# A change to a kernel

A Trainium2 kernel in raw Bass. Each change is traced through the code before it is run; then its result is given, and at the end why.

## The inputs

From the reference program:

~~~python
kernel_name = 'mk_gnn_preln_d2_gnn_r8_20d13c'
~~~

The reference program's inputs, by name, type and shape:

~~~text
x: float32 [1250, 512]
src: int32 [20000]
dst: int32 [20000]
L0_gnn_norm1_g: float32 [512]
L0_gnn_norm1_b: float32 [512]
L0_gnn_norm2_g: float32 [512]
L0_gnn_norm2_b: float32 [512]
L0_gnn_W_conv: float32 [512, 512]
L0_gnn_b_conv: float32 [512]
L0_gnn_Wq: float32 [512, 512]
L0_gnn_Wk: float32 [512, 512]
L0_gnn_Wv: float32 [512, 512]
L0_gnn_Wo: float32 [512, 512]
L0_gnn_proj: float32 [256, 64]
L1_gnn_eps: float32 []
L1_gnn_W1: float32 [512, 1024]
L1_gnn_b1: float32 [1024]
L1_gnn_g1: float32 [1024]
L1_gnn_be1: float32 [1024]
L1_gnn_W2: float32 [1024, 512]
L1_gnn_b2: float32 [512]
L1_gnn_g2: float32 [512]
L1_gnn_be2: float32 [512]
~~~

## The kernel

This version passes the check below. Parts that the changes do not touch are left out, as marked.

~~~python
from contextlib import ExitStack
import concourse.bass as bass
from concourse import mybir
F32 = mybir.dt.float32
F32R = mybir.dt.float32r
F16 = mybir.dt.float16
F8 = mybir.dt.float8e4
I32 = mybir.dt.int32
U8 = mybir.dt.uint8
ALU = mybir.AluOpType
ACT = mybir.ActivationFunctionType
AX = mybir.AxisListType
P = 128
KIB = 1024
N, D, HID, E = 1250, 512, 1024, 20000
HEADS, DH, M, MAXN = 8, 64, 256, 256
LN_EPS = BN_EPS = 1e-5
KEPS = 1e-6
T = 10
L = N // T
FB = D // P
HB = HID // P
CH = 125
NCH = E // CH
G = 8
Q = 4
W = 50
NW = N // W
HW = W // 2
NH = 2 * NW
HALF = T * HW
CODES = 2 * HALF
BIG = 16
CHUNK_ORDER = (0, 2, 1, 3, 5, 4, 6, 7)
FIRST_HALF, SECOND_HALF = 5, 2
CHUNK_COLS = [(0 if j < FIRST_HALF else HALF, CODES if j >= SECOND_HALF else HALF) for j in range(G)]
COLS = [(0, 450), (450, 400), (850, 400)]
NC = len(COLS)
Y_TILES = [(0, 1), (1, 2), (2, 4), (4, 6), (6, 8), (8, 10)]
Y_PIECES = [(a * L, b * L) for a, b in Y_TILES]
Y_OF = [next(j for j, (a, b) in enumerate(Y_TILES) if a <= i < b) for i in range(T)]
WIN_SHIFT, WIN_MUL = 17, 5243
TILE_SHIFT, TILE_MUL = 17, 1049
assert all(d * WIN_MUL >> WIN_SHIFT == d // HW and d * TILE_MUL >> TILE_SHIFT == d // L for d in range(N))
assert NCH == 160 and L * T == N and W * NW == N and CODES <= 512 and BIG * CH <= 2048
PARAMS = [("n1g", FB), ("n1b", FB), ("n2g", FB), ("n2b", FB), ("bc", FB),
          ("b1", HB), ("g1", HB), ("be1", HB), ("b2", FB), ("g2", FB), ("be2", FB)]
NPAR = sum(n for _, n in PARAMS)
# ... lines 49 to 51 left out
SLOTS = [s.split() for s in (
# ... lines 53 to 56 left out
SQ_AT, SPLIT_AT, H_AT = 2, 6, 6
LONE_FROM = 8
COUNT_BANK = [t % 2 if t < LONE_FROM else 0 for t in range(NW)]
COUNT_PREV = [max((u for u in range(t) if COUNT_BANK[u] == COUNT_BANK[t]), default=None) for t in range(NW)]
LAST_IN_1 = max(t for t in range(NW) if COUNT_BANK[t])
assert len(SLOTS) == NW + 1
LAST = "A31 D2 A02 A12 A22 A32".split()
A1_FIRST = [(f, c) for f in (0, 1) for c in range(NC)]
A1_REST = [(f, c) for c in range(NC) for f in (2, 3)]
PAIR_BANKS = {f"UK{g}": (2, 3) for g in range(4)} | {f"{u}{g}": (4, 5) for g in range(4) for u in ("UQ", "QT")}
LONE_BANKS = {name: bank for bank, names in enumerate((
# ... lines 68 to 71 left out
LAST_BANKS = (6, 0, 1, 2, 3, 7)
assert len(LAST_BANKS) == len(LAST)
def plan_banks():
    place, used = {}, [0] * 8
    def take(name, bank):
        place[name] = (bank, used[bank])
        used[bank] += 1
    take("codes", 2)
    take("ranges", 3)
    for slot in SLOTS:
        for name in slot:
            if name in PAIR_BANKS:
                for bank in PAIR_BANKS[name]:
                    take(f"{name}.{bank % 2}", bank)
            elif name in LONE_BANKS:
                take(name, LONE_BANKS[name])
    for name, bank in zip(LAST, LAST_BANKS):
        take(name, bank)
    for n, (f, c) in enumerate(A1_FIRST):
        take(f"B{f}{c}", n)
    take("x0", 6)
    take("x1", 7)
    for i in range(T):
        if i >= 2:
            take(f"x{i}", 6)
        take(f"g{i}", 7)
    for n, (f, c) in enumerate(A1_REST):
        take(f"B{f}{c}", n)
    n = 6
    for b in range(HB):
        for c in range(NC):
            take(f"Z{b}{c}", n % 8)
            n += 1
    n = 0
    for f in range(FB):
        for c in range(NC):
            take(f"U{f}{c}", n % 6)
            n += 1
        for j in range(3):
            take(f"out{f}{j}", 6 + (3 * f + j) % 2)
    take("spare", 0)
    return place
PLACE = plan_banks()
W1_AT = (3, 7)
RAW = [name for slot in SLOTS for name in slot if name[0] == "A"]
OUT_TILES = [(0, 4), (4, 8), (8, 10)]
class Own:
    def __init__(self, eng, sem):
        self.eng, self.sem, self.n = eng, sem, 0
    def mark(self, ins):
        self.n += 1
        ins.then_inc(self.sem, 1)
        return self.n
    def after(self, n):
        self.eng.wait_ge(self.sem, n)
    def step(self, ins):
        self.after(self.mark(ins))
def gnn_kernel(nc, x, src, dst, params, eps, w_conv, wq, wk, wv, wo, proj, w1, w2, out):
    with ExitStack() as ctx:
        sems = {}
        def sem(name):
            if name not in sems:
                sems[name] = ctx.enter_context(nc.semaphore(name))
            return sems[name]
        def place(name, shape, dt, kib):
            pad = nc.sbuf_tensor(name + "_at", [P, int(kib * KIB)], U8)
            pad.__enter__()
            it = nc.sbuf_tensor(name, shape, dt)
            t = it.__enter__()
            it.__exit__(None, None, None)
            pad.__exit__(None, None, None)
            return t
# ... lines 144 to 176 left out
        mv_f = place("mv_f", [P, HB, 2], F32, 86.84375)
        mv_row = place("mv_row", [L, T, 2], F32, 86.90625)
        bn_tmp = place("bn_tmp", [P, 2, HB], F32, 87)
        bn_s = place("bn_s", [P, HB], F32, 87.09375)
        bn_t = place("bn_t", [P, HB], F32, 87.125)
# ... lines 182 to 192 left out
        AT = place("AT", [L, T, N], F16, 8)
# ... lines 194 to 199 left out
        S = place("S", [CH, 2, P, G], F16, 128.5)
# ... lines 201 to 208 left out
        HR = T
        hring = place("hring", [L, HR, D], F32, 182.25)
        x_in = [place(f"x_in{n}", [L, 2, D], F32, at) for n, at in enumerate((45, 49, 53, 57, 61))]
        def x_tile(i):
            return x_in[i // 2][:, i % 2, :]
# ... lines 214 to 239 left out
        x1 = place("x1", [L, T, D], F32, 154)
# ... lines 241 to 251 left out
        ur = place("ur", [P, 2, N], F32, 138)
        orr = place("orr", [P, 2, N], F32, 174)
        banks = [ctx.enter_context(nc.psum_tensor(f"bank{i}", [P, 512], F32)) for i in range(8)]
        full = [sem(f"full{i}") for i in range(8)]
        free = [sem(f"free{i}") for i in range(8)]
        def open_group(eng, name):
            bank, turn = PLACE[name]
            if turn:
                eng.wait_ge(free[bank], turn)
            return banks[bank]
        def close_group(ins, name):
            ins.then_inc(full[PLACE[name][0]], 1)
        def read_group(eng, name):
            bank, turn = PLACE[name]
            eng.wait_ge(full[bank], turn + 1)
            return banks[bank]
        def free_group(ins, name):
            ins.then_inc(free[PLACE[name][0]], 1)
        def counts_of(t):
            return banks[COUNT_BANK[t]][0:L, 0:CODES].rearrange("p (h a b) -> p h a b", h=2, a=T)
        def at_of(A, t):
            return A[:, :, t * W:(t + 1) * W].rearrange("p a (h b) -> p h a b", h=2)
        def heads_of(name):
            g = int(name[2])
            return 2 * g, 2 * g + 1
        def pcol(name, k=0, n=1):
            return par[:, PAR0[name] + k:PAR0[name] + k + n]
        x_t = x.rearrange("(t l) d -> t l d", l=L)
        out_t = out.rearrange("(t l) d -> l t d", l=L)
        dst_t, src_t = (a.rearrange("(c e) -> c e", e=CH) for a in (dst, src))
        def w_t(w):
            return w.rearrange("(k p) n -> p k n", p=P)
        ROWS = (slice(0, 112), slice(112, L))
        def load_x(eng, pair):
            i = 2 * pair
            for r in ROWS:
                eng.dma_start(x_in[pair][r], x_t[i:i + 2].rearrange("t l d -> l t d")[r])\
                   .then_inc(sem(f"d_x{pair}"), 16)
        NCONST = 16
        block = ctx.enter_context(nc.Block())
        @block.sync
        def _(sp):
            for a, d in enumerate((dst_t, src_t)):
                sp.dma_start(edge[:, a, 0, :], d[0:P, :]).then_inc(sem("d_edge"), 16)
            sp.wait_ge(sem("s_epad"), 1)
            for a, d in enumerate((dst_t, src_t)):
                sp.dma_start(edge[0:NCH - P, a, 1, :], d[P:NCH, :]).then_inc(sem("d_edge"), 16)
            load_x(sp, 0)
            load_x(sp, 1)
            sp.dma_start(wB[:], w_t(wk)).then_inc(sem("d_wB"), 16)
            load_x(sp, 2)
            sp.dma_start(wA[:], w_t(wq)).then_inc(sem("d_wA"), 16)
            load_x(sp, 3)
            load_x(sp, 4)
            sp.dma_start(wC[:], w_t(w_conv)).then_inc(sem("d_wC"), 16)
            sp.wait_ge(full[PLACE["K1"][0]], PLACE["K1"][1] + 1)
            sp.dma_start(wB[:], w_t(wv)).then_inc(sem("d_wB"), 16)
            sp.wait_ge(full[PLACE["Q1"][0]], PLACE["Q1"][1] + 1)
            sp.dma_start(wA[:], w_t(wo)).then_inc(sem("d_wA"), 16)
            sp.wait_ge(full[PLACE["WO1"][0]], PLACE["WO1"][1] + 1)
            for half in range(2):
                for r in ROWS:
                    sp.dma_start(x1[r, 5 * half:5 * half + 5, :], x_t[5 * half:5 * half + 5].rearrange("t l d -> l t d")[r])\
                      .then_inc(sem(f"d_x1{half}"), 16)
            sp.dma_start(w1_s[:], w_t(w1)[:, 0:2, :]).then_inc(sem("d_w1"), 16)
            sp.wait_ge(sem("s_w1"), 1)
            sp.dma_start(w1_s[:], w_t(w1)[:, 2:4, :]).then_inc(sem("d_w1"), 16)
            sp.wait_ge(sem("s_w1"), 2)
            for f in range(FB):
                if f == 1:
                    sp.wait_ge(sem("s_x1h"), T)
                    sp.wait_ge(sem("s_hlb"), T)
                    sp.wait_ge(full[PLACE["g9"][0]], PLACE["g9"][1] + 1)
                if f == 2:
                    sp.wait_ge(full[PLACE["Z72"][0]], PLACE["Z72"][1] + 1)
                sp.dma_start(w2_s[f][:], w_t(w2)[:, :, f * P:(f + 1) * P]).then_inc(sem(f"d_w2{f}"), 16)
            for f in range(FB):
                for j, (t0, t1) in enumerate(OUT_TILES):
                    sp.wait_ge(sem("s_out"), 3 * f + j + 1)
                    for r in ROWS:
                        sp.dma_start(out_t[r, t0:t1, f * P:(f + 1) * P], x1[r, t0:t1, f * P:(f + 1) * P])\
                          .then_inc(sem("d_out"), 16)
            sp.wait_ge(sem("d_out"), 16 * FB * len(OUT_TILES) * len(ROWS))
        @block.gpsimd
        def _(pool):
            own = Own(pool, sem("own_pool"))
            pool.memset(edge[:, :, 1, :], 0).then_inc(sem("s_epad"), 1)
            c = sem("s_const")
            own.step(pool.memset(ident[:], 0.0))
            pool.affine_select(out=ident[:], in_=ident[:], compare_op=ALU.not_equal, fill=1.0, base=0,
                               pattern=[[-1, P]], channel_multiplier=1).then_inc(c, 1)
            pool.iota(win_of_lane[:], [[0, 1]], base=0, channel_multiplier=1,
# ... lines 344 to 367 left out
            pool.memset(ATlo_all[:].bitcast(I32), 0).then_inc(sem("s_atlo0"), 1)
            def row_scales(i, n, done):
                s, b = ln_s[:, i:i + n], ln_b[:, i:i + n]
                own.step(pool.tensor_tensor(s, ln_tmp[:, 0, i:i + n], minus_half[0:L, 0:n], ALU.pow))
                pool.tensor_tensor(b, ln_tmp[:, 1, i:i + n], s, ALU.mult).then_inc(done, 1)
            def inverse_root(k, done):
                pool.tensor_tensor(bn_tmp[:, 1, k:k + 1], var_eps[:, k:k + 1], minus_half[:, 0:1], ALU.pow).then_inc(done, 1)
            def batch_scales(k, n, g, b, done):
                s, t = bn_s[:, k:k + n], bn_t[:, k:k + n]
                own.step(pool.tensor_tensor(bn_tmp[:, 1, k:k + n], var_eps[:, k:k + n], minus_half[:, 0:n], ALU.pow))
                own.step(pool.tensor_tensor(s, bn_tmp[:, 1, k:k + n], g, ALU.mult))
                own.step(pool.tensor_tensor(bn_tmp[:, 0, k:k + n], mv_f[:, k:k + n, 0], s, ALU.mult))
                pool.tensor_tensor(t, b, bn_tmp[:, 0, k:k + n], ALU.subtract).then_inc(done, 1)
            for pair in range(T // 2):
                pool.wait_ge(sem("s_mv"), pair + 1)
# ... lines 383 to 393 left out
            def add_rows(i):
                pool.wait_ge(sem("s_hb"), i + 1)
                pool.wait_ge(sem("s_hhb"), i + 1)
                pool.tensor_tensor(x1[:, i, :], x1[:, i, :], hring1[:, i % 3, :], ALU.add).then_inc(sem("s_x1h"), 1)
            for i in range(T):
                pool.wait_ge(sem("s_mvb"), i + 1)
# ... lines 400 to 405 left out
            def low_agg1(order):
                nonlocal n
                for f, ci in order:
                    c0, w = COLS[ci]
                    pool.wait_ge(sem("s_agh1"), n + 1)
                    pool.tensor_tensor(agg_lo[:, f, c0:c0 + w], aggf[:, n % 4, 0:w],
                                       agg_hi[:, f, c0:c0 + w].bitcast(F32), ALU.subtract)\
                        .then_inc(sem("s_agl1"), 1)
                    n += 1
            low_agg1(A1_FIRST)
            low_agg1(A1_REST)
            def low_z(b):
                pool.wait_ge(sem("s_ah"), b + 1)
                pool.tensor_tensor(a_lo[:, b, :], zr[:, b % 2, :], a_hi[:, b, :].bitcast(F32), ALU.subtract)\
                    .then_inc(sem("s_al"), 1)
# ... lines 421 to 427 left out
                batch_scales(f, 1, pcol("g2", f), pcol("be2", f), sem("s_bnu"))
            pool.wait_ge(sem("s_mvu"), FB)
            inverse_root(FB - 1, sem("s_rootu"))
        @block.scalar
        def _(act):
            act.wait_ge(sem("s_const"), NCONST)
            act.activation(neg_id[:], ident[:], ACT.Copy, scale=-1.0).then_inc(sem("s_negid"), 1)
            act.dma_start(par_r[:], params).then_inc(sem("d_par"), 16)
            for a in range(2):
                act.dma_start(proj_d[:, :, a * DH:(a + 1) * DH], proj.rearrange("(a p) d -> p a d", p=P))\
                   .then_inc(sem("d_par"), 16)
            act.dma_start(eps_col[:], eps.broadcast_to([P, 1])).then_inc(sem("d_par"), 16)
            def copy(o, i, scale=1.0):
                return act.activation(o, i, ACT.Copy, scale=scale)
            def rows_T(i):
                ps = read_group(act, f"hT{i}")
                free_group(copy(hT[:, :, i * L:(i + 1) * L],
                                ps[:, 0:FB * L].rearrange("p (f l) -> p f l", f=FB)), f"hT{i}")
            def rows(i):
                act.wait_ge(sem(f"d_x{i // 2}"), 32)
                act.wait_ge(sem("s_rs"), i // 2 + 1)
                act.activation(hring[:, i % HR, :], x_tile(i), ACT.Relu,
                               bias=ln_b[:, i:i + 1], scale=ln_s[:, i:i + 1]).then_inc(sem("s_h"), 1)
            SCALE = float(DH) ** -0.25
            def attention(name):
# ... lines 453 to 520 left out
            def normed(i):
                act.wait_ge(sem("s_bn1"), 1)
                if i >= 2:
                    act.wait_ge(sem("s_hns"), i - 1)
                act.wait_ge(free[PLACE[f"hT{i}"][0]], PLACE[f"hT{i}"][1] + 1)
                for f in range(FB):
                    ins = act.activation(hn[:, i % 2, f, :], hT[:, f, i * L:(i + 1) * L], ACT.Identity,
                                         bias=bn_t[:, f:f + 1], scale=bn_s[:, f:f + 1])
                ins.then_inc(sem("s_hn"), 1)
            def conv_weights():
                act.wait_ge(sem("d_wC"), 16)
                act.activation(sqr[:], wC[:], ACT.Square, accum_out=ssq[:]).then_inc(sem("s_ssq"), 1)
            def conv_weights_high():
                act.wait_ge(sem("s_wscale"), 1)
                act.activation(wC_hi[:], wC[:], ACT.Identity, scale=wscale[:, 0:1]).then_inc(sem("s_wch"), 1)
            def conv_high(i):
                ps = read_group(act, f"G{i}")
                copy(hh[:, i, :], ps[0:L, :]).then_inc(sem("s_gh"), 1)
            def conv_low(i):
                act.wait_ge(sem("s_res"), i + 1)
                free_group(copy(hl[:, i, :], banks[PLACE[f"G{i}"][0]][0:L, :]), f"G{i}")
# ... lines 542 to 550 left out
            def counts_out(name):
                c = int(name[-1])
                c0, w = COLS[c]
                ps = read_group(act, name)
                if name[0] == "D":
                    free_group(copy(rdb[:, c0:c0 + w], ps[:, 0:w]), name)
                else:
                    n = RAW.index(name)
                    if n >= 2:
                        act.wait_ge(sem("s_raw"), n - 1)
                    free_group(copy(raw[:, n % 2, 0:w], ps[:, 0:w]), name)
            def late(name):
                return name[:2] in ("UQ", "MX")
# ... lines 564 to 603 left out
            def rows_T1(i):
                ps = read_group(act, f"g{i}")
                free_group(copy(hT[:, :, i * L:(i + 1) * L],
                                ps[:, 0:FB * L].rearrange("p (f l) -> p f l", f=FB)), f"g{i}")
            for i in range(T):
# ... lines 609 to 613 left out
                act.activation(hring1[:, i % 3, :], x1[:, i, :], ACT.Relu,
                               bias=ln_b[:, i:i + 1], scale=ln_s[:, i:i + 1]).then_inc(sem("s_hb"), 1)
                act.activation(hh[:, i, :], x1[:, i, :], ACT.Relu,
                               bias=ln_b[:, i:i + 1], scale=ln_s[:, i:i + 1]).then_inc(sem("s_hhb"), 1)
                if i:
                    rows_T1(i - 1)
# ... lines 620 to 625 left out
            def high_agg1(order):
                nonlocal n
                for f, ci in order:
                    c0, w = COLS[ci]
                    act.wait_ge(sem("s_agf1"), n + 1)
                    copy(agg_hi[:, f, c0:c0 + w], aggf[:, n % 4, 0:w]).then_inc(sem("s_agh1"), 1)
                    n += 1
            high_agg1(A1_FIRST)
            high_agg1(A1_REST)
            def z_out(b, ci):
                c0, w = COLS[ci]
                if ci == 0 and b >= 2:
                    act.wait_ge(sem("s_al"), b - 1)
                ps = read_group(act, f"Z{b}{ci}")
                ins = act.activation(zr[:, b % 2, c0:c0 + w], ps[:, 0:w], ACT.Identity, bias=pcol("b1", b))
                free_group(ins, f"Z{b}{ci}")
            def z_norm(b):
                act.wait_ge(sem("s_bnz"), b + 1)
                for c0, w in [(0, N)] if b < HB - 1 else COLS:
                    z = zr[:, b % 2, c0:c0 + w]
                    act.activation(z, z, ACT.Relu, bias=bn_t[:, b:b + 1], scale=bn_s[:, b:b + 1])\
                       .then_inc(sem("s_a"), 1)
            def w2_high(f):
                act.wait_ge(sem(f"d_w2{f}"), 16)
                if f == 1:
                    act.wait_ge(full[PLACE["Z72"][0]], PLACE["Z72"][1] + 1)
                copy(w2_hi[f][:], w2_s[f][:]).then_inc(sem("s_w2h"), 1)
# ... lines 653 to 656 left out
                z_out(b, 1)
                z_out(b, 2)
                if b == 1:
                    w2_high(0)
            z_norm(HB - 1)
            w2_high(1)
            def u_out(f, ci):
                c0, w = COLS[ci]
                ps = read_group(act, f"U{f}{ci}")
                ins = act.activation(ur[:, f % 2, c0:c0 + w], ps[:, 0:w], ACT.Identity, bias=pcol("b2", f))
                free_group(ins, f"U{f}{ci}")
            def u_norm(f):
                act.wait_ge(sem("s_bnu"), f + 1)
                if f >= 2:
                    act.wait_ge(full[PLACE[f"out{f - 2}2"][0]], PLACE[f"out{f - 2}2"][1] + 1)
                for j, (t0, t1) in enumerate(OUT_TILES):
                    if f == FB - 1 and j == 1:
                        continue
                    act.activation(orr[:, f % 2, t0 * L:t1 * L], ur[:, f % 2, t0 * L:t1 * L], ACT.Relu,
                                   bias=bn_t[:, f:f + 1], scale=bn_s[:, f:f + 1]).then_inc(sem(f"s_o{j}"), 1)
            for f in range(FB):
                u_out(f, 0)
                if f:
                    u_norm(f - 1)
                u_out(f, 1)
                u_out(f, 2)
                if f == 0:
                    w2_high(2)
                    w2_high(3)
            u_norm(FB - 1)
        @block.vector
        def _(dve):
            own = Own(dve, sem("own_dve"))
            dve.wait_ge(sem("d_edge"), 64)
            own.mark(dve.tensor_scalar(quo[:, 0], edge[:, 0], float(WIN_MUL), None, ALU.mult))
            own.step(dve.tensor_scalar(quo[:, 1], edge[:, 1], float(TILE_MUL), None, ALU.mult))
            own.mark(dve.tensor_scalar(quo[:, 0], quo[:, 0], WIN_SHIFT, None, ALU.logical_shift_right))
            own.step(dve.tensor_scalar(quo[:, 1], quo[:, 1], TILE_SHIFT, None, ALU.logical_shift_right))
            own.mark(dve.scalar_tensor_tensor(code_r[:, 0], quo[:, 0], float(HALF - HW), edge[:, 0], ALU.mult, ALU.add))
            own.mark(dve.scalar_tensor_tensor(code_r[:, 2], quo[:, 1], float(-L), edge[:, 1], ALU.mult, ALU.add))
# ... lines 697 to 700 left out
            def row_terms(i):
                dve.tensor_scalar(ln_tmp[:, 0, i:i + 1], mv_row[:, i, 1:2], LN_EPS, None, ALU.add)
                return dve.tensor_scalar(ln_tmp[:, 1, i:i + 1], mv_row[:, i, 0:1], -1.0, None, ALU.mult)
            def row_stats(i):
                dve.wait_ge(sem(f"d_x{i // 2}"), 32)
                own.step(dve.bn_stats(st_row[:, i % 2, :], x_tile(i)))
                own.step(dve.bn_aggr(mv_row[:, i, :], st_row[:, i % 2, :]))
                ins = row_terms(i)
                if i % 2:
                    ins.then_inc(sem("s_mv"), 1)
# ... lines 711 to 721 left out
            free_group(ins, "ranges")
            dve.wait_ge(free[PLACE["ranges"][0]], PLACE["ranges"][1] + 1)
            own.step(dve.tensor_tensor(sel[:, 0, :], sel[:, 1, :], chunk_down[:], ALU.mult))
            own.step(dve.tensor_tensor(sel[:, 1, :], sel[:, 1, :], chunk_up[:], ALU.mult))
# ... lines 726 to 733 left out
            def window_rows():
                ps = read_group(dve, "RG")
                own.step(dve.tensor_copy(win_p[:], ps[0:NW, 0:4]))
                dve.sem_inc(free[PLACE["RG"][0]], 1)
                lo0, hi0, lo1, hi1 = (win_p[:, k:k + 1] for k in range(4))
                own.mark(dve.scalar_tensor_tensor(win_f[:, 0:1], hi1, float(FIRST_HALF - G), hi0, ALU.add, ALU.max))
                own.mark(dve.scalar_tensor_tensor(win_f[:, 1:2], lo0, float(SECOND_HALF), lo1, ALU.add, ALU.subtract))
                own.step(dve.tensor_scalar(win[:, 0:1], lo0, 0.0, None, ALU.add))
                own.step(dve.scalar_tensor_tensor(win_f[:, 2:3], win_f[:, 0:1], float(-FIRST_HALF), lo0, ALU.add, ALU.subtract))
                own.step(dve.scalar_tensor_tensor(win[:, 1:2], win_f[:, 2:3], 0.0, win_f[:, 1:2], ALU.max, ALU.max))
                dve.sem_inc(sem("s_ranges"), 1)
            def lanes(slot, c):
                a = slo[:, bass.ds(c, G)].unsqueeze(1).broadcast_to([CH, P, G])
                dve.tensor_tensor(S[:, slot], iota_lane[0:CH], a, ALU.is_equal)
            def one_hot(slot, t, c, j, a, b):
                return dve.tensor_scalar(ring[:, slot, j, a:b], iota_code[0:CH, a:b], code[:, bass.ds(c + j, 1)],
                                         float(-CODES * t), ALU.subtract, ALU.is_equal)
            dve.wait_ge(free[PLACE["codes"][0]], PLACE["codes"][1] + 1)
            n_raw = [0]
            def attention(name):
                if name == "P":
                    ps = read_group(dve, name)
                    own.mark(dve.tensor_reduce(most[:], ps[0:1, 32:32 + NH], AX.X, ALU.max))
                    free_group(dve.tensor_copy(diag[:], ps[:, 0:32].rearrange("p (a n h) -> p a h n", a=2, n=2)), name)
                    dve.wait_ge(free[PLACE[name][0]], PLACE[name][1] + 1)
                elif name[:2] == "UK":
                    for j, h in enumerate(heads_of(name)):
# ... lines 761 to 764 left out
                elif name[:2] == "MX":
# ... lines 766 to 770 left out
                    dve.scalar_tensor_tensor(nbk[:, 2 * g:2 * g + 2, :], diag[:, 1, 2 * g:2 * g + 2, :], -1.0,
                                             kmaxall[:, 2 * g:2 * g + 2].unsqueeze(2).broadcast_to([P, 2, 2]),
                                             ALU.mult, ALU.subtract).then_inc(sem("s_nbk"), 1)
                elif name[:2] == "UQ":
                    for j, h in enumerate(heads_of(name)):
                        ps = read_group(dve, f"{name}.{j}")
                        own.step(dve.tensor_reduce(qmax[:, h, :], ps[:].rearrange("p (n m) -> p n m", n=2), AX.X, ALU.max))
                        dve.scalar_tensor_tensor(nbq[:, h, :], diag[:, 0, h, :], -1.0, qmax[:, h, :],
                                                 ALU.mult, ALU.subtract).then_inc(sem("s_nbq"), 1)
                elif name[0] == "O":
                    g = int(name[1])
# ... lines 782 to 790 left out
                elif name[0] == "D":
# ... lines 792 to 796 left out
                    else:
                        dve.wait_ge(free[PLACE[name][0]], PLACE[name][1] + 1)
                        ps = d
                    own.step(dve.tensor_scalar(d, ps, 1.0, wscale[:, 0:1], ALU.max, ALU.mult))
# ... lines 801 to 814 left out
            n_deg = [0]
            def feature_stats(f, ci, ap):
                return dve.bn_stats(st_f[:, f, ci, :], ap)
            def tile_stats(i):
                dve.wait_ge(free[PLACE[f"hT{i}"][0]], PLACE[f"hT{i}"][1] + 1)
                for f in range(FB):
                    own.mark(dve.bn_stats(st_1[:, f, i, :], hT[:, f, i * L:(i + 1) * L]))
            def normed_parts(i):
                dve.wait_ge(sem("s_hn"), i + 1)
                if i == 0:
                    dve.wait_ge(sem("s_wcl"), 1)
                if i >= 2:
                    dve.wait_ge(full[PLACE[f"G{i - 2}"][0]], PLACE[f"G{i - 2}"][1] + 1)
                own.step(dve.tensor_copy(hn_hi[:, i % 2], hn[:, i % 2]))
                dve.tensor_tensor(hn_lo[:, i % 2], hn[:, i % 2], hn_hi[:, i % 2], ALU.subtract).then_inc(sem("s_hns"), 1)
            def feature_moments(f):
                return dve.bn_aggr(mv_f[:, f, :], st_f[:, f].rearrange("p c s -> p (c s)"))
            def feature_terms(f, n):
                return dve.tensor_scalar(var_eps[:, f:f + n], mv_f[:, f:f + n, 1], BN_EPS, None, ALU.add)
# ... lines 834 to 843 left out
            def low_counts(t):
                if t == 0:
                    dve.wait_ge(sem("s_atlo0"), 1)
                with dve.If_lt(big_r, span_r):
                    dve.wait_ge(sem("s_at"), t + 1)
                    dve.tensor_tensor(at_of(ATlo, t), counts_of(t), at_of(AT, t), ALU.subtract, saturate=False)\
                       .then_inc(sem(f"s_lo{t % 2}"), 1)
                with dve.Else():
                    dve.wait_ge(sem("s_win"), t + 1)
                    dve.sem_inc(sem(f"s_lo{t % 2}"), 1)
            def load_range(t):
                dve.load([lo_r[t % 2], out_r[t % 2]], win[t:t + 1, :])
            def first_lanes(t):
                if t >= 2:
                    dve.wait_ge(sem("s_win"), t - 1)
                lanes(t % 2, dve.snap(lo_r[t % 2], min_val=0, max_val=NCH - 1))
            def first_chunks(t):
                lo = dve.snap(lo_r[t % 2], min_val=0, max_val=NCH - 1)
                for n, j in enumerate(CHUNK_ORDER):
                    ins = one_hot(t % 2, t, lo, j, *CHUNK_COLS[j])
                    if n % Q == Q - 1:
                        ins.then_inc(sem("s_hot"), 1)
                dve.reg_add(made, made, 1)
# ... lines 867 to 881 left out
            def mean_rows(name):
# ... lines 883 to 889 left out
                if name in RAW:
                    dve.wait_ge(free[PLACE[name][0]], PLACE[name][1] + 1)
                    dve.tensor_tensor(tmp, raw[:, RAW.index(name) % 2, 0:w], rdb[:, c0:c0 + w], ALU.mult)\
                       .then_inc(sem("s_raw"), 1)
                    dve.wait_ge(sem("s_raw"), RAW.index(name) + 1)
                else:
                    ps = read_group(dve, name)
                    free_group(dve.tensor_tensor(tmp, ps[:, 0:w], rdb[:, c0:c0 + w], ALU.mult), name)
                    dve.wait_ge(free[PLACE[name][0]], PLACE[name][1] + 1)
                own.mark(dve.scalar_tensor_tensor(hT[:, f, c0:c0 + w], tmp, neg_bc[:, f:f + 1], hT[:, f, c0:c0 + w],
                                                  ALU.max, ALU.add))
# ... lines 901 to 909 left out
            def piece(name):
                if name[0] == "A":
                    mean_rows(name)
                elif name[0] not in "GR":
                    attention(name)
                if name == "WO1":
                    att_in[0] = True
                    own.after(own.n)
                    for early in RAW:
                        f, ci = int(early[1]), int(early[2])
                        if early in held:
                            own.mark(feature_stats(f, ci, hT[:, f, COLS[ci][0]:sum(COLS[ci])]))
# ... lines 922 to 956 left out
                if t == SPLIT_AT:
                    normed_parts(0)
                if 0 < t - H_AT - 1 < T:
                    normed_parts(t - H_AT - 1)
                for name in SLOTS[t]:
                    piece(name)
            low_counts(NW - 1)
            for name in SLOTS[NW] + LAST:
                piece(name)
            def last_scales(k, g, b, root, done):
                own.mark(dve.scalar_tensor_tensor(bn_tmp[:, 0, k:k + 1], mv_f[:, k, 0:1], -1.0, g, ALU.mult, ALU.mult))
                dve.wait_ge(root, 1)
                own.step(dve.tensor_tensor(bn_s[:, k:k + 1], bn_tmp[:, 1, k:k + 1], g, ALU.mult))
                own.step(dve.scalar_tensor_tensor(bn_t[:, k:k + 1], bn_tmp[:, 1, k:k + 1], bn_tmp[:, 0, k:k + 1], b,
                                                  ALU.mult, ALU.add))
                dve.sem_inc(done, 1)
            dve.wait_ge(sem("d_par"), 64)
            own.mark(dve.tensor_scalar(eps1[:], eps_col[:], 1.0, None, ALU.add))
            k, y = FB - 1, hT[:, FB - 1, 0:L]
            last_scales(k, pcol("n2g", k), pcol("n2b", k), sem("s_root2"), sem("s_bn2"))
            dve.tensor_scalar(y, y, bn_s[:, k:k + 1], bn_t[:, k:k + 1], ALU.mult, ALU.add).then_inc(sem("s_ynd"), 1)
            def low_rows(i):
                dve.wait_ge(sem("s_hb"), i + 1)
                dve.wait_ge(sem("s_hhb"), i + 1)
                dve.tensor_tensor(hl[:, i, :], hring1[:, i % 3, :], hh[:, i, :], ALU.subtract)\
                   .then_inc(sem("s_hlb"), 1)
            for i in range(T):
# ... lines 984 to 987 left out
                free_group(ins, f"x{i}")
                dve.wait_ge(free[PLACE[f"x{i}"][0]], PLACE[f"x{i}"][1] + 1)
                own.step(dve.bn_stats(st_row[:, i % 2, :], x1[:, i, :]))
                own.step(dve.bn_aggr(mv_row[:, i, :], st_row[:, i % 2, :]))
# ... lines 992 to 1002 left out
            for k, (f, ci) in enumerate(A1_FIRST + A1_REST):
                c0, w = COLS[ci]
                if k == 0:
                    dve.wait_ge(free[7], PLACE["g9"][1] + 1)
                ps = read_group(dve, f"B{f}{ci}")
                if k >= 4:
                    dve.wait_ge(sem("s_agl1"), k - 3)
                ins = dve.scalar_tensor_tensor(aggf[:, k % 4, 0:w], hT[:, f, c0:c0 + w], eps1[:, 0:1],
                                               ps[:, 0:w], ALU.mult, ALU.add).then_inc(sem("s_agf1"), 1)
                dve.wait_ge(sem("s_agf1"), k + 1)
                dve.sem_inc(free[PLACE[f"B{f}{ci}"][0]], 1)
            def z_stats(b, ci):
                c0, w = COLS[ci]
                bank, turn = PLACE[f"Z{b}{ci}"]
                dve.wait_ge(free[bank], turn + 1)
                own.mark(feature_stats(b, ci, zr[:, b % 2, c0:c0 + w]))
            def z_high(b):
                dve.wait_ge(sem("s_a"), b + 1)
                dve.tensor_copy(a_hi[:, b, :], zr[:, b % 2, :]).then_inc(sem("s_ah"), 1)
            def w2_low(f):
                dve.wait_ge(sem("s_w2h"), f + 1)
                dve.tensor_tensor(w2_lo[f][:], w2_s[f][:], w2_hi[f][:].bitcast(F32), ALU.subtract)\
                   .then_inc(sem("s_w2"), 1)
# ... lines 1026 to 1037 left out
                dve.wait_ge(sem("s_a"), HB + ci)
                z, hi = zr[:, (HB - 1) % 2, c0:c0 + w], a_hi[:, HB - 1, c0:c0 + w]
                own.step(dve.tensor_copy(hi, z))
                dve.tensor_tensor(a_lo[:, HB - 1, c0:c0 + w], z, hi.bitcast(F32), ALU.subtract)\
                   .then_inc(sem("s_al_last"), 1)
            w2_low(1)
            dve.wait_ge(sem("s_x1h"), T)
            def out_add(f, pieces):
                for j in pieces:
                    t0, t1 = OUT_TILES[j]
                    ps = read_group(dve, f"out{f}{j}")
                    o = x1[:, t0:t1, f * P:(f + 1) * P]
                    u = ps[0:L, 0:(t1 - t0) * P].rearrange("p (t d) -> p t d", d=P)
                    own.step(dve.scalar_tensor_tensor(o, u, 0.0, o, ALU.max, ALU.add))
                    dve.sem_inc(free[PLACE[f"out{f}{j}"][0]], 1)
                    dve.sem_inc(sem("s_out"), 1)
            for f in range(FB):
                for ci in range(NC):
                    c0, w = COLS[ci]
                    bank, turn = PLACE[f"U{f}{ci}"]
                    dve.wait_ge(free[bank], turn + 1)
                    own.mark(feature_stats(f, ci, ur[:, f % 2, c0:c0 + w]))
                    if f and ci:
                        out_add(f - 1, ((0, 1), (2,))[ci - 1])
                own.after(own.n)
                own.step(feature_moments(f))
                feature_terms(f, 1).then_inc(sem("s_mvu"), 1)
                if f == FB - 1:
                    last_scales(f, pcol("g2", f), pcol("be2", f), sem("s_rootu"), sem("s_bnu"))
                if f == 0:
                    w2_low(2)
                    w2_low(3)
            f, (t0, t1) = FB - 1, OUT_TILES[1]
            dve.wait_ge(full[PLACE[f"out{f - 2}2"][0]], PLACE[f"out{f - 2}2"][1] + 1)
            dve.tensor_scalar(orr[:, f % 2, t0 * L:t1 * L], ur[:, f % 2, t0 * L:t1 * L], bn_s[:, f:f + 1],
                              bn_t[:, f:f + 1], ALU.mult, ALU.add).then_inc(sem("s_o1"), 1)
            out_add(f, range(3))
        @block.tensor
        def _(pe):
            def mm(o, l, r, start, stop):
                return pe.matmul(o, l, r, start=start, stop=stop, skip_group_check=True)
            pe.wait_ge(sem("s_const"), NCONST)
            pe.wait_ge(sem("s_prep"), 1)
            rest = NCH - P
            ps = open_group(pe, "codes")
            for a, k in enumerate((1, 2)):
# ... lines 1084 to 1093 left out
            def turn_rows(i, rows, slots, h_done, name):
                pe.wait_ge(sem(h_done), i + 1)
                ps = open_group(pe, name)
                for f in range(FB):
                    ins = pe.transpose(ps[:, f * L:(f + 1) * L], rows[:, i % slots, f * P:(f + 1) * P], ident[0:L, 0:L])
                close_group(ins, name)
            def split3(ps, w, wts, acts, ks):
                (w_hi, w_lo), (x_hi, x_lo) = wts, acts
                n = 0
                for k in ks:
                    for a, b in ((w_hi, x_hi), (w_hi, x_lo), (w_lo, x_hi)):
                        ins = mm(ps[:, 0:w], a(k), b(k), n == 0, n == 3 * len(ks) - 1)
                        n += 1
                return ins
            def aggregate(kind, blocks, ci):
                c0, w = COLS[ci]
                groups = []
                for f in blocks:
                    ps, fs = open_group(pe, f"{kind}{f}{ci}"), slice(f * P, (f + 1) * P)
                    groups.append((ps[:, 0:w],
                                   [(h[:, k, fs], AT[:, k, c0:c0 + w]) for k in range(T) for h in (hh, hl)],
                                   [(h[:, k, fs], ATlo[:, k, c0:c0 + w]) for k in range(T) for h in (hh, hl)]))
                for f, ins in zip(blocks, accumulate(groups)):
                    close_group(ins, f"{kind}{f}{ci}")
            hT_ready = [False]
            def released(name):
                bank, turn = PLACE[name]
                pe.wait_ge(free[bank], turn + 1)
            def low_done(windows):
                pe.wait_ge(sem("s_lo0"), (windows + 1) // 2)
                pe.wait_ge(sem("s_lo1"), windows // 2)
# ... lines 1125 to 1313 left out
            def count(ps, t, j, a, b, start, stop):
                return mm(ps[:, a:b], S[:, t % 2, :, j], ring[:, t % 2, j, a:b], start, stop)
# ... lines 1316 to 1350 left out
            def agg1_rows(k):
                pe.wait_ge(sem("s_hlb"), k + 1)
                for f, ci in A1_FIRST:
                    c0, w = COLS[ci]
                    name = f"B{f}{ci}"
                    ps = open_group(pe, name) if k == 0 else banks[PLACE[name][0]]
                    fs = slice(f * P, (f + 1) * P)
                    mm(ps[:, 0:w], hh[:, k, fs], AT[:, k, c0:c0 + w], k == 0, False)
                    ins = mm(ps[:, 0:w], hl[:, k, fs], AT[:, k, c0:c0 + w], False, k == T - 1)
                    if k == T - 1:
                        close_group(ins, name)
            def agg1_extra():
                pe.wait_ge(sem("s_hlb"), T)
                with pe.If_lt(big_r, most_r):
                    for f, ci in A1_FIRST:
                        c0, w = COLS[ci]
                        fs = slice(f * P, (f + 1) * P)
                        for k in range(T):
                            for h in (hh, hl):
                                mm(banks[PLACE[f"B{f}{ci}"][0]][:, 0:w], h[:, k, fs], ATlo[:, k, c0:c0 + w], False, False)
                pe.end_ifs()
            def y_done(i, f):
                if f == FB - 1 and i == 0:
                    pe.wait_ge(sem("s_ynd"), 1)
                else:
                    pe.wait_ge(sem("s_yna"), (1, 2, 3 if i == 0 else 4, 4 + Y_OF[i])[f])
            def keep_busy(n, ps):
                for _ in range(n):
                    mm(ps[:, 0:COLS[0][1]], ones16[:], iota_code[:, 0:COLS[0][1]], True, True)
# ... lines 1380 to 1400 left out
            for b in range(HB):
                for ci in range(NC):
                    c0, w = COLS[ci]
                    if b == 0:
                        pe.wait_ge(sem("s_agl1"), len(A1_FIRST) + 2 * (ci + 1))
                    ps = open_group(pe, f"Z{b}{ci}")
                    bs = slice(b * P, (b + 1) * P)
                    ins = split3(ps, w, (lambda k: w1_hi[:, k, bs], lambda k: w1_lo[:, k, bs]),
                                 (lambda k: agg_hi[:, k, c0:c0 + w], lambda k: agg_lo[:, k, c0:c0 + w]), range(FB))
                    close_group(ins, f"Z{b}{ci}")
            def out_rows(f, pieces):
                for j in pieces:
                    t0, t1 = OUT_TILES[j]
                    pe.wait_ge(sem(f"s_o{j}"), f + 1)
                    ps = open_group(pe, f"out{f}{j}")
                    for i in range(t0, t1):
                        ins = pe.transpose(ps[0:L, (i - t0) * P:(i - t0 + 1) * P],
                                           orr[:, f % 2, i * L:(i + 1) * L], ident[:])
                    close_group(ins, f"out{f}{j}")
            for f in range(FB):
                pe.wait_ge(sem("s_w2"), f + 1)
                if f == 0:
                    for k in range(HB):
# ... lines 1424 to 1434 left out
                    continue
                for ci in range(NC):
                    c0, w = COLS[ci]
                    ps = open_group(pe, f"U{f}{ci}")
                    ins = split3(ps, w, (lambda k: w2_hi[f][:, k, :], lambda k: w2_lo[f][:, k, :]),
                                 (lambda k: a_hi[:, k, c0:c0 + w], lambda k: a_lo[:, k, c0:c0 + w]), range(HB))
                    close_group(ins, f"U{f}{ci}")
                    if ci:
                        out_rows(f - 1, ((0, 1), (2,))[ci - 1])
            keep_busy(20, open_group(pe, "spare"))
            out_rows(FB - 1, range(3))
def kernel(**inputs):
    import numpy as _np
    import concourse.bacc as _bacc
    from concourse import mybir as _mybir
    from concourse.bass_utils import run_bass_kernel_spmd as _run
    def get(name):
        return _np.ascontiguousarray(inputs[name])
    p0, p1 = "L0_gnn_", "L1_gnn_"
    names = [p0 + "norm1_g", p0 + "norm1_b", p0 + "norm2_g", p0 + "norm2_b", p0 + "b_conv",
             p1 + "b1", p1 + "g1", p1 + "be1", p1 + "b2", p1 + "g2", p1 + "be2"]
    arrays = {
        "x": get("x"), "src": get("src"), "dst": get("dst"),
        "params": _np.concatenate([get(n) for n in names]).reshape(NPAR, P),
        "eps": get(p1 + "eps").reshape(1, 1),
        "w_conv": get(p0 + "W_conv"), "wq": get(p0 + "Wq"), "wk": get(p0 + "Wk"), "wv": get(p0 + "Wv"),
        "wo": get(p0 + "Wo"), "proj": get(p0 + "proj"), "w1": get(p1 + "W1"), "w2": get(p1 + "W2"),
    }
    nc = _bacc.Bacc("TRN2", target_bir_lowering=False, num_devices=1)
    args = {k: nc.dram_tensor(k, a.shape, _mybir.dt.from_np(a.dtype), kind="ExternalInput").ap()
            for k, a in arrays.items()}
    o = nc.dram_tensor("out", (N, D), _mybir.dt.float32, kind="ExternalOutput").ap()
    gnn_kernel(nc, out=o, **args)
    r = _run(nc, [arrays], core_ids=[0])
    return r.results[0]["out"]
~~~

## The check

Each version is built for the chip and then run in the instruction-level simulator with its race detector on. The run must end, and the outputs must be finite and agree with the reference within bounds. A version can fail by a data race, a semaphore race, a deadlock, NaN or inf, wrong values, a read of memory that it has not written, or a refusal by the build. The simulator fills memory that was never written with NaN and refuses most reads of bytes that still belong to an earlier tile.

## Change 1, to the kernel above

~~~diff
--- before.py
+++ after.py
@@ -107,14 +107,21 @@
         for c in range(NC):
             take(f"U{f}{c}", n % 6)
             n += 1
-        for j in range(3):
+        for j in range(len(OUT_TILES) if f < FB - 1 else 0):
             take(f"out{f}{j}", 6 + (3 * f + j) % 2)
-    take("spare", 0)
+    for j, bank in enumerate(END_BANKS):
+        take(f"out{FB - 1}{j}", bank)
     return place
-PLACE = plan_banks()
 W1_AT = (3, 7)
 RAW = [name for slot in SLOTS for name in slot if name[0] == "A"]
 OUT_TILES = [(0, 4), (4, 8), (8, 10)]
+END_TILES = [(0, 2), (2, 4), (4, 6), (6, 8), (8, 10)]
+END_ORDER, END_BANKS, END_DVE = (1, 0, 3, 2, 4), (7, 0, 1, 2, 6), (1, 3)
+def out_tiles(f):
+    return END_TILES if f == FB - 1 else OUT_TILES
+def out_order(f):
+    return END_ORDER if f == FB - 1 else range(len(OUT_TILES))
+PLACE = plan_banks()
 class Own:
     def __init__(self, eng, sem):
         self.eng, self.sem, self.n = eng, sem, 0
@@ -287,6 +294,10 @@
             for r in ROWS:
                 eng.dma_start(x_in[pair][r], x_t[i:i + 2].rearrange("t l d -> l t d")[r])\
                    .then_inc(sem(f"d_x{pair}"), 16)
+        def store(eng, f, j, r):
+            t0, t1 = out_tiles(f)[j]
+            eng.dma_start(out_t[r, t0:t1, f * P:(f + 1) * P], x1[r, t0:t1, f * P:(f + 1) * P])\
+               .then_inc(sem("d_out"), 16)
         NCONST = 16
         block = ctx.enter_context(nc.Block())
         @block.sync
@@ -326,12 +337,11 @@
                     sp.wait_ge(full[PLACE["Z72"][0]], PLACE["Z72"][1] + 1)
                 sp.dma_start(w2_s[f][:], w_t(w2)[:, :, f * P:(f + 1) * P]).then_inc(sem(f"d_w2{f}"), 16)
             for f in range(FB):
-                for j, (t0, t1) in enumerate(OUT_TILES):
-                    sp.wait_ge(sem("s_out"), 3 * f + j + 1)
-                    for r in ROWS:
-                        sp.dma_start(out_t[r, t0:t1, f * P:(f + 1) * P], x1[r, t0:t1, f * P:(f + 1) * P])\
-                          .then_inc(sem("d_out"), 16)
-            sp.wait_ge(sem("d_out"), 16 * FB * len(OUT_TILES) * len(ROWS))
+                for n, j in enumerate(out_order(f)):
+                    sp.wait_ge(sem("s_out"), 3 * f + n + 1)
+                    for r in ROWS if f < FB - 1 else ROWS[:1]:
+                        store(sp, f, j, r)
+            sp.wait_ge(sem("d_out"), 16 * len(ROWS) * sum(len(out_tiles(f)) for f in range(FB)))
         @block.gpsimd
         def _(pool):
             own = Own(pool, sem("own_pool"))
@@ -663,17 +673,24 @@
             def u_out(f, ci):
                 c0, w = COLS[ci]
                 ps = read_group(act, f"U{f}{ci}")
+                if f == FB - 1:
+                    act.wait_ge(sem("s_end_stats"), ci + 1)
                 ins = act.activation(ur[:, f % 2, c0:c0 + w], ps[:, 0:w], ACT.Identity, bias=pcol("b2", f))
                 free_group(ins, f"U{f}{ci}")
             def u_norm(f):
                 act.wait_ge(sem("s_bnu"), f + 1)
                 if f >= 2:
                     act.wait_ge(full[PLACE[f"out{f - 2}2"][0]], PLACE[f"out{f - 2}2"][1] + 1)
-                for j, (t0, t1) in enumerate(OUT_TILES):
-                    if f == FB - 1 and j == 1:
+                if f == FB - 1:
+                    for ci in range(NC):
+                        bank, turn = PLACE[f"U{f}{ci}"]
+                        act.wait_ge(free[bank], turn + 1)
+                for j, (t0, t1) in enumerate(out_tiles(f)):
+                    if f == FB - 1 and j in END_DVE:
                         continue
                     act.activation(orr[:, f % 2, t0 * L:t1 * L], ur[:, f % 2, t0 * L:t1 * L], ACT.Relu,
-                                   bias=bn_t[:, f:f + 1], scale=bn_s[:, f:f + 1]).then_inc(sem(f"s_o{j}"), 1)
+                                   bias=bn_t[:, f:f + 1], scale=bn_s[:, f:f + 1])\
+                       .then_inc(sem(f"s_o{j}" if f < FB - 1 else f"s_e{j}"), 1)
             for f in range(FB):
                 u_out(f, 0)
                 if f:
@@ -684,6 +701,9 @@
                     w2_high(2)
                     w2_high(3)
             u_norm(FB - 1)
+            for n, j in enumerate(END_ORDER):
+                act.wait_ge(sem("s_out"), 3 * (FB - 1) + n + 1)
+                store(act, FB - 1, j, ROWS[1])
         @block.vector
         def _(dve):
             own = Own(dve, sem("own_dve"))
@@ -963,8 +983,9 @@
             low_counts(NW - 1)
             for name in SLOTS[NW] + LAST:
                 piece(name)
-            def last_scales(k, g, b, root, done):
+            def last_scales(k, g, b, root, done, meanwhile=lambda: None):
                 own.mark(dve.scalar_tensor_tensor(bn_tmp[:, 0, k:k + 1], mv_f[:, k, 0:1], -1.0, g, ALU.mult, ALU.mult))
+                meanwhile()
                 dve.wait_ge(root, 1)
                 own.step(dve.tensor_tensor(bn_s[:, k:k + 1], bn_tmp[:, 1, k:k + 1], g, ALU.mult))
                 own.step(dve.scalar_tensor_tensor(bn_t[:, k:k + 1], bn_tmp[:, 1, k:k + 1], bn_tmp[:, 0, k:k + 1], b,
@@ -1044,34 +1065,51 @@
             dve.wait_ge(sem("s_x1h"), T)
             def out_add(f, pieces):
                 for j in pieces:
-                    t0, t1 = OUT_TILES[j]
+                    t0, t1 = out_tiles(f)[j]
                     ps = read_group(dve, f"out{f}{j}")
                     o = x1[:, t0:t1, f * P:(f + 1) * P]
                     u = ps[0:L, 0:(t1 - t0) * P].rearrange("p (t d) -> p t d", d=P)
-                    own.step(dve.scalar_tensor_tensor(o, u, 0.0, o, ALU.max, ALU.add))
+                    ins = dve.scalar_tensor_tensor(o, u, 0.0, o, ALU.max, ALU.add)
+                    if f == FB - 1:
+                        ins.then_inc(sem("s_out"), 1)
+                        continue
+                    own.step(ins)
                     dve.sem_inc(free[PLACE[f"out{f}{j}"][0]], 1)
                     dve.sem_inc(sem("s_out"), 1)
             for f in range(FB):
                 for ci in range(NC):
                     c0, w = COLS[ci]
                     bank, turn = PLACE[f"U{f}{ci}"]
-                    dve.wait_ge(free[bank], turn + 1)
-                    own.mark(feature_stats(f, ci, ur[:, f % 2, c0:c0 + w]))
-                    if f and ci:
+                    if f < FB - 1:
+                        dve.wait_ge(free[bank], turn + 1)
+                        own.mark(feature_stats(f, ci, ur[:, f % 2, c0:c0 + w]))
+                    else:
+                        ps = read_group(dve, f"U{f}{ci}")[:, 0:w]
+                        feature_stats(f, ci, ps).then_inc(sem("s_end_stats"), 1)
+                    if f and ci and (f, ci) != (FB - 1, NC - 1):
                         out_add(f - 1, ((0, 1), (2,))[ci - 1])
                 own.after(own.n)
+                if f == FB - 1:
+                    dve.wait_ge(sem("s_end_stats"), NC)
                 own.step(feature_moments(f))
                 feature_terms(f, 1).then_inc(sem("s_mvu"), 1)
                 if f == FB - 1:
-                    last_scales(f, pcol("g2", f), pcol("be2", f), sem("s_rootu"), sem("s_bnu"))
+                    own.step(dve.tensor_scalar(mv_f[:, f, 0:1], mv_f[:, f, 0:1], pcol("b2", f), None, ALU.add))
+                    last_scales(f, pcol("g2", f), pcol("be2", f), sem("s_rootu"), sem("s_bnu"),
+                                lambda: out_add(f - 1, (2,)))
                 if f == 0:
                     w2_low(2)
                     w2_low(3)
-            f, (t0, t1) = FB - 1, OUT_TILES[1]
+            f = FB - 1
             dve.wait_ge(full[PLACE[f"out{f - 2}2"][0]], PLACE[f"out{f - 2}2"][1] + 1)
-            dve.tensor_scalar(orr[:, f % 2, t0 * L:t1 * L], ur[:, f % 2, t0 * L:t1 * L], bn_s[:, f:f + 1],
-                              bn_t[:, f:f + 1], ALU.mult, ALU.add).then_inc(sem("s_o1"), 1)
-            out_add(f, range(3))
+            for ci in range(NC):
+                bank, turn = PLACE[f"U{f}{ci}"]
+                dve.wait_ge(free[bank], turn + 1)
+            for j in END_DVE:
+                t0, t1 = END_TILES[j]
+                dve.tensor_scalar(orr[:, f % 2, t0 * L:t1 * L], ur[:, f % 2, t0 * L:t1 * L], bn_s[:, f:f + 1],
+                                  bn_t[:, f:f + 1], ALU.mult, ALU.add).then_inc(sem(f"s_e{j}"), 1)
+            out_add(f, END_ORDER)
         @block.tensor
         def _(pe):
             def mm(o, l, r, start, stop):
@@ -1410,8 +1448,11 @@
                     close_group(ins, f"Z{b}{ci}")
             def out_rows(f, pieces):
                 for j in pieces:
-                    t0, t1 = OUT_TILES[j]
-                    pe.wait_ge(sem(f"s_o{j}"), f + 1)
+                    t0, t1 = out_tiles(f)[j]
+                    if f < FB - 1:
+                        pe.wait_ge(sem(f"s_o{j}"), f + 1)
+                    else:
+                        pe.wait_ge(sem(f"s_e{j}"), 1)
                     ps = open_group(pe, f"out{f}{j}")
                     for i in range(t0, t1):
                         ins = pe.transpose(ps[0:L, (i - t0) * P:(i - t0 + 1) * P],
@@ -1441,8 +1482,8 @@
                     close_group(ins, f"U{f}{ci}")
                     if ci:
                         out_rows(f - 1, ((0, 1), (2,))[ci - 1])
-            keep_busy(20, open_group(pe, "spare"))
-            out_rows(FB - 1, range(3))
+            keep_busy(12, open_group(pe, f"out{FB - 1}3"))
+            out_rows(FB - 1, END_ORDER)
 def kernel(**inputs):
     import numpy as _np
     import concourse.bacc as _bacc
~~~

### Trace

1. The hunks, in order.
- `plan_banks`: `out{f}{j}` for f<3 keep three tiles, "spare" goes, and `out30..out34` take banks 7, 0, 1, 2, 6. `PLACE = plan_banks()` moves below the new constants.
- New `store` helper. SP's last loop issues only `ROWS[:1]` for f=3, and its `d_out` total changes.
- ACT: `u_out(3,·)` waits on new `s_end_stats`. `u_norm(3)` waits on `free` of U30..U32, writes tiles 0, 2, 4 and raises `s_e{j}`. ACT then stores `ROWS[1]`.
- DVE: `last_scales` gets `meanwhile`. For f=3 `out_add` raises `s_out` from the instruction. Statistics of f=3 read PSUM, b2 is added to the mean, and two `orr` tiles are written.
- PE: `out_rows(3)` waits on `s_e{j}`, and `keep_busy(12)` uses `out33`'s bank.

2. Are names defined before use? `plan_banks` reads `OUT_TILES` and `END_BANKS` at its call, which now stands after both. Between the old place and the new one only `W1_AT`, `RAW`, tile constants and two functions are evaluated, none needing `PLACE`. `for r in ROWS if f < FB - 1 else ROWS[:1]` parses as a conditional iterable. Closed.

3. Bank turns. U0x use banks 0,1,2; U1x 3,4,5; U2x 0,1,2; U3x 3,4,5. The early outs: out00 6, out01 7, out02 6, out10 7, out11 6, out12 7, out20 6, out21 7, out22 6. The end tiles: out30 follows out21 on bank 7, out31 follows U20, out32 follows U21, out33 follows U22, and out34 follows out22 on bank 6. `open_group` waits for `free[bank]` at that turn. The U2x frees come from ACT's `free_group(ins, f"U{f}{ci}")`, those of out21 and out22 from DVE's `dve.sem_inc(free[...])`, still executed for f=2. The end tiles never raise `free`, and nothing takes those banks afterwards.

4. `keep_busy(12, open_group(pe, "out33"))` writes 450 columns of bank 2 without a close. Could it disturb a reader? The open has waited for U22's free, and statistics of f=2 read `ur`, not that bank. DVE's read of out33 needs `full[2]` to rise, and only `close_group` after the out33 transposes raises it. Dummies and transposes are both TensorE instructions; the Trainium skill's PSUM page says PSUM writes land in issue order on that engine. The transposes cover columns 0:256, and DVE reads just `(t1 - t0) * P` = 256. No stale column is consumed.

5. Statistics from PSUM. `read_group(dve, "U30")` waits for `full[3]`; `feature_stats(f, ci, ps)` reads 450, 400 or 400 fp32 columns, within a bank, and VectorE may read PSUM. ACT also reads U30: do the two collide? The skill's PSUM page makes two engines reading one bank and quadrant an error. ACT's `act.wait_ge(sem("s_end_stats"), ci + 1)` precedes its activation: values 1, 2, 3 match the three `then_inc`s. DVE never returns to those banks, and PE opens no more groups there.

6. Values. Formerly the statistics were of `ur = ps + b2`; now of `ps`. Variance is unchanged by b2. The mean is repaired by `tensor_scalar(mv_f[:, f, 0:1], ..., pcol("b2", f), None, ALU.add)`, after `own.step(feature_moments(f))` and itself stepped before `last_scales` reads it. `bn_aggr` is preceded by `wait_ge(s_end_stats, NC)`, which covers the statistics that no longer enter `own`. POOL's `inverse_root` takes only `var_eps`, whose writer raises `s_mvu`.

7. Lost ordering: the old DVE waited `free` of each U3x, thereby knowing `ur` was complete. Who covers `ur` now? DVE's loop over NC waits `free[bank]` at turn+1 before its `orr` writes, and ACT has the same loop in `u_norm(3)`. As for the overwrite of `ur[:, 1]` by u_out(3,0): f=1's statistics finished before `s_bnu` reached 2, and ACT passed that in `u_norm(1)`.

8. Does the old wait also order `s_bnu`? ACT's `u_norm(2)` waits for 3, of which POOL's `batch_scales` gives the third; DVE gives the fourth. Could DVE's arrive early? DVE's third statistic needs U32. PE runs `out_rows(2,(0,1))` before U32, and that waits `s_o0`, `s_o1` at 3, raised by ACT after its `s_bnu` wait passed. DVE moreover waits `s_rootu` from POOL first. Ordered.

9. `orr[:, 1]`, f=3 over f=1: ACT and DVE both wait `full` of out12 (bank 7), closed after out10 and out11 by PE. DVE tiles 1 and 3 cover 250:500 and 750:1000; ACT's cover the other three, disjoint. DVE's tiles lack Relu, but `out_add` applies `ALU.max` with 0.0, so the sum is the same.

10. `last_scales` with `meanwhile`: `bn_tmp[:, 0, 3]` is marked, then `out_add(2,(2,))` steps with a later number, and the `bn_s` step waits again before `bn_t` reads `bn_tmp[:, 0, 3]`. Can `out22` hang there? PE needs `s_o2` at 3 from `u_norm(2)`, which lies after u_out(3,0) and before u_out(3,1). u_out(3,0) needs `s_end_stats` 1, raised by DVE at ci=0. It also needs out20 freed, done by `out_add(2,(0,1))` at ci=1. No cycle.

11. The end chain. DVE writes e1 and e3 without waiting on PE's end tiles; ACT writes e0, e2, e4 likewise. PE goes 1,0,3,2,4, and DVE's `out_add(f, END_ORDER)` uses the same order. out34's bank 6 needs out22's free, given in `meanwhile`; out30's bank 7 needs out21's. ACT's `s_out` waits come after `u_norm(3)`, so they delay nobody.

12. `s_out`: f=0..2 give 1..9 and f=3 gives 10..14. The ninth is a `sem_inc` after its step, before the tenth is issued. The n-th wait, 10+n, matches the n-th tile in `END_ORDER` on SP and ACT. `d_out`: early 9 tiles × 2 parts = 18, end 5 on SP + 5 on ACT = 10; the target is 16·2·(9+5) = 448 = 16·28. Only the full total is waited for, so mixing two queues is harmless. SP and ACT read disjoint partitions 0:112 and 112:125.

13. Six semaphore names are new (`s_end_stats`, `s_e0`..`s_e4`); the chip has 256. The omitted lines prevent a full count, though the printed names are fewer. No SBUF buffer is added.

14. Weighing: no fault stands. The riskiest new access is DVE's PSUM statistics on U3x beside ACT's copy, closed by `act.wait_ge(sem("s_end_stats"), ci + 1)`. Next comes the `ur` read, closed by the two loops on `free`. The forecast is a pass.

Verdict before the run: it passes the check (chance of passing: 88 in 100).

### Result

The version passed the check. It also gave the right result on a Trainium2 chip.

## Why change 1 passed

A near version failed with a data race:

~~~text
PsumBankConflict: PSUM bank conflict (core 0): Activation READ(bank3) and the earlier DVE READ(bank3) both use PSUM bank 3, partitions 0-31, and nothing orders them: the earlier instruction is DVE instruction #628 and engine Activation is only synchronized with DVE instructions through #622.
Prior Instruction I-7638 : DVE BNStats wait:S[full3]>=15 out=[dt.float32@st_f_set+54:[[144, 128], [1, 6]]] in=[dt.float32@bank3_set:[[512, 128], [1, 450]]]  update:S[own_dve]++1
[cut]
~~~

From that version to this one:

~~~diff
--- before.py
+++ after.py
@@ -674,4 +674,6 @@
                 c0, w = COLS[ci]
                 ps = read_group(act, f"U{f}{ci}")
+                if f == FB - 1:
+                    act.wait_ge(sem("s_end_stats"), ci + 1)
                 ins = act.activation(ur[:, f % 2, c0:c0 + w], ps[:, 0:w], ACT.Identity, bias=pcol("b2", f))
                 free_group(ins, f"U{f}{ci}")
@@ -680,4 +682,8 @@
                 if f >= 2:
                     act.wait_ge(full[PLACE[f"out{f - 2}2"][0]], PLACE[f"out{f - 2}2"][1] + 1)
+                if f == FB - 1:
+                    for ci in range(NC):
+                        bank, turn = PLACE[f"U{f}{ci}"]
+                        act.wait_ge(free[bank], turn + 1)
                 for j, (t0, t1) in enumerate(out_tiles(f)):
                     if f == FB - 1 and j in END_DVE:
@@ -1079,8 +1085,11 @@
                         own.mark(feature_stats(f, ci, ur[:, f % 2, c0:c0 + w]))
                     else:
-                        own.mark(feature_stats(f, ci, read_group(dve, f"U{f}{ci}")[:, 0:w]))
+                        ps = read_group(dve, f"U{f}{ci}")[:, 0:w]
+                        feature_stats(f, ci, ps).then_inc(sem("s_end_stats"), 1)
                     if f and ci and (f, ci) != (FB - 1, NC - 1):
                         out_add(f - 1, ((0, 1), (2,))[ci - 1])
                 own.after(own.n)
+                if f == FB - 1:
+                    dve.wait_ge(sem("s_end_stats"), NC)
                 own.step(feature_moments(f))
                 feature_terms(f, 1).then_inc(sem("s_mvu"), 1)
@@ -1094,5 +1103,7 @@
             f = FB - 1
             dve.wait_ge(full[PLACE[f"out{f - 2}2"][0]], PLACE[f"out{f - 2}2"][1] + 1)
-            dve.wait_ge(free[PLACE[f"U{f}{NC - 1}"][0]], PLACE[f"U{f}{NC - 1}"][1] + 1)
+            for ci in range(NC):
+                bank, turn = PLACE[f"U{f}{ci}"]
+                dve.wait_ge(free[bank], turn + 1)
             for j in END_DVE:
                 t0, t1 = END_TILES[j]
@@ -1472,5 +1483,5 @@
                     if ci:
                         out_rows(f - 1, ((0, 1), (2,))[ci - 1])
-            keep_busy(12, open_group(pe, f"out{FB - 1}{END_ORDER[-1]}"))
+            keep_busy(12, open_group(pe, f"out{FB - 1}3"))
             out_rows(FB - 1, END_ORDER)
 def kernel(**inputs):
~~~

The place most likely to break is U30 in bank 3. For f=3 DVE's `feature_stats(f, ci, ps)` reads the PSUM bank directly, while ACT's `u_out` reads the same bank. Both engines wait for `full[bank]`, which PE raises once for both, so that wait does not order them against each other.

The deciding rule is on the Trainium skill's PSUM page: two engines on one bank and quadrant at once collide, reads against reads included. The checker applies it too, in `PsumBankConflict`.

In the passing version the statistics raise `s_end_stats`, and ACT executes `act.wait_ge(sem("s_end_stats"), ci + 1)` before its activation, with 1, 2, 3 for banks 3, 4, 5.

The near version's statistics only did `S[own_dve]++1`, and its `u_out` had no wait on DVE. Its message names exactly that pair: DVE `BNStats` on `bank3` over 450 columns, writing `st_f_set+54`, and an Activation read of bank3 with Activation synchronized only through #622 while the read is #628.

The kernel before the change was protected because its statistics read `ur` in SBUF, after `dve.wait_ge(free[bank], turn + 1)`. By the skill page the near version risks a hardware `PSUM_COLLISION` and wrong data; no chip run of it is shown.

The trace in hindsight. The forecast was right. Step 5 decided it: it asked whether ACT and DVE collide on U3x and closed the question with the `s_end_stats` wait, the line the near version lacked. Two steps are false in a detail. Step 6 says `inverse_root` "takes only `var_eps`"; the line also reads `minus_half`. The mean is still not among its inputs. Step 13 says "the chip has 256" semaphores; 256 is the number per NeuronCore, of which some are reserved.

Recounted and true: 448 = 16·28, fourteen `s_out` increments, six new semaphore names, and the bank list of step 3. Step 8 takes POOL's third `s_bnu` from a loop whose header is left out, and step 13 could not total the semaphores. The run settles both for this version.

To carry over. When a change moves one engine's read from an SBUF copy to the PSUM bank that another engine also reads, check for a semaphore between the two readers: a shared wait on the producer orders neither against the other, and the skill's PSUM page counts read against read as a collision.
